# A change to a kernel

A Trainium2 kernel in raw Bass. Each change is traced through the code before it is run; then its result is given, and at the end why.

## The inputs

The reference program's inputs, by name, type and shape:

~~~text
x: float32 [16, 256, 256]
ctx_1024: float32 [16, 256, 256]
mask_BxS2_if1: int32 [16, 256]
L0_attn_w_qkv: float32 [768, 256]
L0_attn_w_proj: float32 [256, 256]
L0_attn_q_norm_w: float32 [16]
L0_attn_k_norm_w: float32 [16]
L0_xattn_Wq: float32 [256, 256]
L0_xattn_Wk: float32 [256, 256]
L0_xattn_Wv: float32 [256, 256]
L0_xattn_Wo: float32 [256, 256]
L0_ffn_routing_token: float32 [256]
L0_ffn_gamma_l: float32 [256]
L0_ffn_w1_l: float32 [128, 256]
L0_ffn_b1_l: float32 [128]
L0_ffn_w2_l: float32 [256, 128]
L0_ffn_b2_l: float32 [256]
L0_ffn_gamma_h: float32 [256]
L0_ffn_w1_h: float32 [1024, 256]
L0_ffn_b1_h: float32 [1024]
L0_ffn_w2_h: float32 [256, 1024]
L0_ffn_b2_h: float32 [256]
~~~

## The kernel

This version passes the check below. Parts that the changes do not touch are left out, as marked.

~~~python
from contextlib import ExitStack
import numpy as np
import concourse.bass as bass
from concourse import mybir
B, T, D, H = 16, 256, 256, 16
HD = D // H
P = 128
TT = T // P
C = D // P
HC = P // HD
TERMS_Q = (0, 0, 0, 1, 1, 2)
TERMS_K = (0, 1, 2, 0, 1, 0)
NPROD = len(TERMS_Q) * HD
ROW_BIAS = NPROD
ROW_MAX = NPROD + 1
K_MAX = ROW_MAX
K_ALL = ROW_MAX + 3
VW = 32
HG = 4
NG = H // HG
FCH = 9
LIGHT = FCH - 1
BIG = -1e30
NORM_EPS, LN_EPS = 1e-6, 1e-5
def build(nc, io):
    f32, bf16, i32 = mybir.dt.float32, mybir.dt.bfloat16, mybir.dt.int32
    ALU, ACT, AX = mybir.AluOpType, mybir.ActivationFunctionType, mybir.AxisListType
    ctx = ExitStack()
    with ctx:
        def sb(name, shape, dt=f32):
            return ctx.enter_context(nc.sbuf_tensor(name, shape, dt))
        def sem(name):
            return ctx.enter_context(nc.semaphore(name))
# ... lines 34 to 45 left out
        xT = sb("xT", [P, C, T]); ctxT = sb("ctxT", [P, C, T]); x1T = sb("x1T", [P, C, T])
        xnT = sb("xnT", [P, C, T])
        x0 = sb("x0", [P, TT, D]); x1c = sb("x1c", [P, TT, D])
# ... lines 49 to 57 left out
        x2b = sb("x2b", [P, TT, D]); rr2 = sb("rr2", [P, TT]); ssm = sb("ssm", [P, TT])
# ... lines 59 to 62 left out
        va = [None] + [sb(f"va{a}", [P, TT, H, VW]) for a in (1, 2)]
        mx = [None] + [sb(f"mx{a}", [P, H, 3]) for a in (1, 2)]
        nm = [None] + [sb(f"nm{a}", [P, TT, H]) for a in (1, 2)]
        nr = [None] + [sb(f"nr{a}", [P, TT, H]) for a in (1, 2)]
        mp = [None] + [sb(f"mp{a}", [P, TT, 3, H], bf16) for a in (1, 2)]
        mT = [None] + [sb(f"mT{a}", [3 * H, T], bf16) for a in (1, 2)]
        pr = sb("pr", [P, 2 * HG, 3 * P])
        oT = [None] + [sb(f"oT{a}", [P, NG, T]) for a in (1, 2)]
        rden = [None] + [sb(f"rden{a}", [P, TT, H]) for a in (1, 2)]
        on = [None] + [sb(f"on{a}", [P, TT, D]) for a in (1, 2)]
        onT = [None] + [sb(f"onT{a}", [P, C, T]) for a in (1, 2)]
        g = sb("g", [P, FCH, T])
        nd = [None] + [[nc.dram_tensor(f"nd{a}{s}", [3, C, P, T], bf16) for s in "qk"] for a in (1, 2)]
        md = [None] + [nc.dram_tensor(f"md{a}", [3, H * T], bf16) for a in (1, 2)]
        kb = nc.dram_tensor("kb", [B, T], bf16)
        bank = [ctx.enter_context(nc.psum_tensor(f"bank{i}", [P, 512], f32)) for i in range(8)]
        bankb = [bk[:, :].bitcast(bf16) for bk in bank]
        FFN_BANK, OT_BANK = 7, 6
        MAX_BANK, TOK_BANK, DIM_BANK, PROJ_BANK = (None, 5, 3), (None, 2, 4), (None, 2, 2), (None, 6, 3)
        SPLIT_BANK = (None, (4, 5), (2, 3))
        def two(name):
            return [None, sem(name + "1"), sem(name + "2")]
        s_weights = sem("weights_loaded"); s_const = sem("consts_ready"); s_setup = sem("setup_step")
        s_kb = sem("keybias_stored"); s_pool = sem("pool_step")
        s_xT = sem("xT_loaded"); s_ctxT = sem("ctxT_loaded"); s_x0 = sem("x0_loaded")
        s_qk1 = sem("qk1_ready"); s_sq = sem("squares_ready"); s_ss = sem("dve_ss"); s_rr = sem("rr_ready"); s_ms = sem("meansq_ready")
        s_qn = sem("qn_ready"); s_rot = sem("pool_rot"); s_rope = sem("rope_ready")
        s_v = two("v_ready"); s_va = two("va_ready")
        s_nat = two("nat_ready"); s_hi = two("hi_ready"); s_rest = two("dve_rest"); s_mid = two("dve_mid")
        s_split = two("split_ready"); s_nd = [None] + [[sem(f"nat_stored{a}{s}") for s in "qk"] for a in (1, 2)]; s_stk = two("stack_loaded")
        s_s = two("scores_ready"); s_mx = two("max_ready"); s_nm = two("dve_nm"); s_mp = two("maxparts_ready")
        s_mt = two("maxT_ready"); s_mT = two("maxT_copied"); s_md = two("max_stored"); s_ml = two("max_loaded")
        s_st = two("scoresT_ready"); s_exp = two("exp_ready"); s_prob = two("probs_ready")
        s_pv = two("out_ready"); s_oT = two("outT_copied"); s_ott = two("outtok_ready")
        s_rd = two("dve_rden"); s_on = two("on_ready"); s_ont = two("onT_ready"); s_onT = two("onT_copied")
        s_o = [None, sem("proj1_ready"), sem("proj2_ready"), sem("ffn_ready")]
        s_y = [None] + [sem(f"dve_y{a}") for a in (1, 2, 3)]
# ... lines 100 to 104 left out
        s_x1t = sem("x1T_ready"); s_x1T = sem("x1T_copied")
        s_ss2 = sem("ss2_ready"); s_sc2 = sem("scale2_ready"); s_ssm = sem("ssm_ready"); s_xn = sem("xn_ready")
        s_xnt = sem("xnT_ready"); s_xnT = sem("xnT_copied"); s_x2b = sem("x2b_ready"); s_x1c = sem("x1c_ready"); s_new = sem("dve_newton")
        s_h = sem("hidden_ready"); s_g = sem("gelu_ready"); s_out = sem("out_stored")
        def wait(eng, s, value):
            if isinstance(value, int) and value <= 0:
                return
            eng.wait_ge(s, value)
        def wait_apart(eng, *waits):
            waits = [(s, v if isinstance(v, int) else eng.to_reg(v)) for s, v in waits]
            eng.wait_ge(s_const, 1)
            for s, value in waits:
                wait(eng, s, value)
        def live(b):
            return not isinstance(b, int) or 0 <= b < B
        def iterations(step, eng):
            for i in range(-1, 4):
                step(i)
            with eng.Fori(4, B - 2) as i:
                step(i)
            for i in range(B - 2, B + 3):
                step(i)
        block = ctx.enter_context(nc.Block())
        @block.sync
        def _(sp):
            def load(dst, src, s):
                sp.dma_start(dst, src).then_inc(s, 16)
# ... lines 132 to 147 left out
            def stacks(a, b):
                for nth, s in enumerate((None, (0, 1), (1, 0))[a]):
                    wait_apart(sp, (s_split[a], 2 * b + nth + 1))
                    wait_apart(sp, (s_stk[a], NSTK[a] * 16 * b))
                    load(nd[a][s].ap().rearrange("p c r t -> r (p c) t"),
                         nat[a][s][:, :, :].rearrange("r p (c t) -> r (p c) t", c=C), s_nd[a][s])
                wait_apart(sp, (s_pv[a], NG * b))
                if a == 2:
                    load(stk[2][1][ROW_BIAS:ROW_BIAS + 1, :, :],
# ... lines 157 to 162 left out
            def maxima(a, b):
                wait_apart(sp, (s_mT[a], b + 1))
                wait_apart(sp, (s_ml[a], 16 * b))
                load(md[a].ap().rearrange("p (h t) -> (p h) t", h=H), mT[a][:, :], s_md[a])
                wait_apart(sp, (s_md[a], 16 * (b + 1)))
                load(stk[a][0][ROW_MAX:ROW_MAX + 3, :, :], md[a].ap().rearrange("p (h t) -> p h t", h=H), s_ml[a])
            def tokens(dram, b):
                return dram[bass.ds(b, 1)].rearrange("o (t p) d -> p (o t) d", p=P)
            def dims(dram, b):
                return dram[bass.ds(b, 1)].rearrange("o (c p) t -> p (o c) t", p=P)
            NSTK = [0, 2 * len(TERMS_Q), 2 * len(TERMS_Q) + 1]
            def step(i):
                if live(i):
                    wait_apart(sp, (s_y[1], i))
                    load(x0[:, :, :], tokens(io["x"], i), s_x0)
                    maxima(1, i)
                if live(i - 1):
                    stacks(2, i - 1)
                if live(i):
                    wait_apart(sp, (s_v[2], i))
                    load(ctxT[:, :, :], dims(io["ctxT"], i), s_ctxT)
                if live(i - 3):
                    wait_apart(sp, (s_x[3], TT * (i - 2)))
                    load(tokens(io["out"], i - 3), xo[3][:, :, :], s_out)
                if live(i - 1):
                    maxima(2, i - 1)
                if live(i + 1):
                    stacks(1, i + 1)
                if live(i + 2):
                    wait_apart(sp, (s_v[1], i + 2))
                    load(xT[:, :, :], dims(io["xT"], i + 2), s_xT)
# ... lines 194 to 201 left out
        def _(pe):
            def mm(out, lhsT, rhs, start, stop, check=False):
                return nc.tensor.matmul(out, lhsT, rhs, start=start, stop=stop, skip_group_check=check)
            def tok_proj(out, src, t, w, lo, n):
                for c in range(C):
                    last = mm(out, src[:, c, t * P:(t + 1) * P], w[:, c, lo:lo + n], c == 0, c == C - 1)
                return last
            def dim_proj(out, w, lo, src):
                for c in range(C):
                    last = mm(out, w[:, c, lo:lo + P], src[:, c, :], c == 0, c == C - 1)
                return last
            def four_transposes(k, src):
                for c in range(C):
                    for t in range(TT):
                        last = nc.tensor.transpose(bank[k][:, c * T + t * P:c * T + (t + 1) * P],
                                                   src[:, t, c * P:(c + 1) * P], idf[:, :])
                return last
            def qk1(b):
                pe.wait_ge(s_xT, 16 * (b + 1))
                for t in range(TT):
                    tok_proj(bank[(1, 4)[t]][:, :], xT, t, wqk1, 0, 2 * D).then_inc(s_qk1, 1)
            def v1(b):
                for t in range(TT):
                    last = tok_proj(bank[0][:, t * D:(t + 1) * D], xT, t, wv1, 0, D)
                last.then_inc(s_v[1], 1)
            def transpose_x1(b):
                pe.wait_ge(s_x[1], TT * (b + 1))
                four_transposes(6, xo[1]).then_inc(s_x1t, 1)
            def qkv2(b):
                pe.wait_ge(s_ctxT, 16 * (b + 1))
                wait(pe, s_y[2], b)
                for c in range(C):
                    last = dim_proj(bank[3][:, c * T:(c + 1) * T], wk2, c * P, ctxT)
                last.then_inc(s_nat[2], 1)
                for t in range(TT):
                    last = tok_proj(bank[0][:, t * D:(t + 1) * D], ctxT, t, wv2, 0, D)
                last.then_inc(s_v[2], 1)
                pe.wait_ge(s_x1T, b + 1)
                for c in range(C):
                    last = dim_proj(bank[2][:, c * T:(c + 1) * T], wq2, c * P, x1T)
                last.then_inc(s_nat[2], 1)
            def transpose_xn(b):
                pe.wait_ge(s_xn, TT * (b + 1))
                four_transposes(5, xn).then_inc(s_xnt, 1)
            def hidden(b, j):
                k = 4 + j % 2
                if j == 0:
                    pe.wait_ge(s_xnT, b + 1)
                    if live(b + 3):
                        pe.wait_ge(s_qn, TT * (b + 4))
                elif j >= 2:
                    pe.wait_ge(s_g, FCH * b + j - 1)
                dim_proj(bank[k][:, 0:T], w1, j * P, xnT).then_inc(s_h, 1)
            def transpose_qk1(b):
                pe.wait_ge(s_rope, TT * (b + 1))
                wait(pe, s_g, FCH * (b - 2))
                for s in range(2):
                    four_transposes(4 + s, qr[:, :, s * D:(s + 1) * D]).then_inc(s_nat[1], 1)
            def scores(a, b, h):
                if h == 0:
                    pe.wait_ge(s_stk[a], 16 * (12 if a == 1 else 13) * (b + 1))
                    pe.wait_ge(s_va[a], b + 1)
                if h == 1 and a == 2 and live(b + 2):
                    pe.wait_ge(s_qn, TT * (b + 2) + 1)
                if h >= 2:
                    pe.wait_ge(s_mx[a], H * b + h - 1)
                k = h % 2
                q, kk = stk[a]
                blocks = bank[k][:, 0:3 * P].rearrange("p (k t) -> p k t", k=3)
                mm(blocks[:, 0:3:2, :], idb[:, :], cmask[:, :, :], True, False, True)
                mm(bank[k][:, 0:P], q[0:K_MAX, h, 0:P], kk[0:K_MAX, h, 0:P], False, False, True)
                mm(bank[k][:, P:3 * P], q[0:K_MAX, h, P:T], kk[0:K_MAX, h, :], False, True, True).then_inc(s_s[a], 1)
            def transpose_max(a, b):
                wait_apart(pe, (s_mp[a], b + 1))
                for t in range(TT):
                    last = nc.tensor.transpose(bankb[MAX_BANK[a]][0:3 * H, t * P:(t + 1) * P], mp[a][:, t, :, :], idb[:, :])
                last.then_inc(s_mt[a], 1)
            def scores_t(a, b, h):
                if h == 0:
                    pe.wait_ge(s_ml[a], 16 * (b + 1))
                    if a == 1:
                        wait(pe, s_rest[2], 2 * b)
                k = 2 + h % 2
                if h >= 2:
                    pe.wait_ge(s_exp[a], H * b + h - 1)
                q, kk = stk[a]
                mm(bank[k][:, 0:T], kk[0:K_ALL, h, 0:P], q[0:K_ALL, h, :], True, True)
                mm(bank[k][:, T:3 * P], kk[0:K_ALL, h, P:T], q[0:K_ALL, h, P:T], True, True).then_inc(s_st[a], 1)
            def values(a, b, gr):
                pe.wait_ge(s_prob[a], H * b + HG * (gr + 1))
                if gr == 0 and a == 2 and live(b + 1):
                    pe.wait_ge(s_y[1], b + 2)
                if gr > 0:
                    pe.wait_ge(s_oT[a], NG * b + gr)
                for key in range(2):
                    for j in range(HG):
                        h = HG * gr + j
                        out = bank[OT_BANK][VW * j:VW * (j + 1), :]
                        if key == 0:
                            mm(out[:, 0:T], va[a][:, 0, h, :], pr[:, h % (2 * HG), 0:T], True, False, True)
                        else:
                            last = mm(out[:, P:T], va[a][:, 1, h, :], pr[:, h % (2 * HG), T:3 * P], False, True, True)
                last.then_inc(s_pv[a], 1)
            def out_tokens(a, b):
                pe.wait_ge(s_oT[a], NG * (b + 1))
                for t in range(TT):
                    for gr in range(NG):
                        last = nc.tensor.transpose(bank[TOK_BANK[a] + t][:, gr * P:(gr + 1) * P],
                                                   oT[a][:, gr, t * P:(t + 1) * P], idf[:, :])
                    last.then_inc(s_ott[a], 1)
            def out_dims(a, b):
                pe.wait_ge(s_on[a], TT * (b + 1))
                four_transposes(DIM_BANK[a], on[a]).then_inc(s_ont[a], 1)
            def out_proj(a, b):
                pe.wait_ge(s_onT[a], b + 1)
                for t in range(TT):
                    last = tok_proj(bank[PROJ_BANK[a]][:, t * D:(t + 1) * D], onT[a], t, (None, wo1, wo2)[a], 0, D)
                last.then_inc(s_o[a], 1)
            def ffn_out(b, t, j):
                if t == 0 and j == 0:
                    wait(pe, s_y[3], b)
                if t == 0:
                    pe.wait_ge(s_g, FCH * b + j + 1)
                last = mm(bank[FFN_BANK][:, t * D:(t + 1) * D], g[:, j, t * P:(t + 1) * P], w2[:, j, :],
                          j == 0, j == FCH - 1)
                if t == TT - 1 and j == FCH - 1:
                    last.then_inc(s_o[3], 1)
            def phase(heads, others):
                for h in range(H + 1):
                    for other in others.get(h, []):
                        other()
                    if heads and h < H:
                        heads(h)
            def step(i):
                s, c, f, l = i, i - 1, i - 2, i - 3
                out2 = {2: [lambda: out_tokens(2, f)], 7: [lambda: out_dims(2, f)],
                        12: [lambda: out_proj(2, f)]} if live(f) else {}
                phase((lambda h: scores(1, s, h)) if live(s) else None, out2)
                if live(s):
                    transpose_max(1, s)
                if live(c):
                    transpose_x1(c)
                    qkv2(c)
                if live(i + 1):
                    qk1(i + 1)
                others = {}
                for j in range(FCH):
                    if live(l):
                        others.setdefault(2 * j if j < 8 else H - 1, []).append(lambda j=j: ffn_out(l, 1, j))
                if live(f):
                    others.setdefault(9, []).append(lambda: transpose_xn(f))
                if live(s):
                    for gr in range(NG):
                        others.setdefault(min(HG * gr + HG + 2, H), []).append(lambda gr=gr: values(1, s, gr))
                phase((lambda h: scores_t(1, s, h)) if live(s) else None, others)
                others = {}
                if live(s):
                    others = {3: [lambda: out_tokens(1, s)], 7: [lambda: out_dims(1, s)],
                              11: [lambda: out_proj(1, s)]}
                if live(f):
                    for j in range(FCH):
                        others.setdefault(1 + 3 * j // 2, []).append(lambda j=j: hidden(f, j))
                phase((lambda h: scores(2, c, h)) if live(c) else None, others)
                if live(c):
                    transpose_max(2, c)
                if live(i + 1):
                    transpose_qk1(i + 1)
                    v1(i + 1)
                others = {}
                if live(f):
                    for j in range(FCH):
                        others.setdefault(0 if j < 5 else 3 * (j - 5) + 1, []).append(lambda j=j: ffn_out(f, 0, j))
                if live(c):
                    for gr in range(NG):
                        others.setdefault(min(HG * gr + HG + 2, H), []).append(lambda gr=gr: values(2, c, gr))
                phase((lambda h: scores_t(2, c, h)) if live(c) else None, others)
            pe.wait_ge(s_weights, 16 * N_WEIGHTS)
            pe.wait_ge(s_const, 1)
            pe.wait_ge(s_setup, N_SETUP)
            iterations(step, pe)
        @block.scalar
        def _(act):
            def copy(out, in_):
                return nc.scalar.activation(out, in_, ACT.Copy)
            def copy_v(a, b):
                act.wait_ge(s_v[a], b + 1)
                wait(act, s_pv[a], NG * b)
                copy(va[a][:, :, :, 0:HD], bank[0][:, :].rearrange("p (t h d) -> p t h d", t=TT, h=H))\
                    .then_inc(s_va[a], 1)
            def copy_dims(dst, k):
                return copy(dst[:, :, :], bank[k][:, :].rearrange("p (c t) -> p c t", c=C))
            def copy_out(a, b):
                act.wait_ge(s_ont[a], b + 1)
                copy_dims(onT[a], DIM_BANK[a]).then_inc(s_onT[a], 1)
            def exponentials(a, b, h):
                act.wait_ge(s_st[a], H * b + h + 1)
                if h >= 2 * HG:
                    act.wait_ge(s_pv[a], NG * b + h // HG - 1)
                else:
                    if a == 1:
                        wait(act, s_pv[2], NG * (b - 1) - 1 + h // HG)
                    elif live(b + 1):
                        act.wait_ge(s_pv[1], NG * (b + 2) - 1 + h // HG)
                    else:
                        act.wait_ge(s_pv[2], NG * b - 1 + h // HG)
                nc.scalar.activation(pr[:, h % (2 * HG), :], bank[2 + h % 2][:, 0:3 * P], ACT.Exp, scale=HD ** -0.5)\
                    .then_inc(s_exp[a], 1)
            def step(i):
                s, c, f = i, i - 1, i - 2
                if live(f):
                    copy_out(2, f)
                if live(c):
                    act.wait_ge(s_x1t, c + 1)
                    wait(act, s_nat[2], 2 * c)
                    copy_dims(x1T, 6).then_inc(s_x1T, 1)
                    high_part(2, c, 1, 0)
                    copy_v(2, c)
                    high_part(2, c, 0, 1)
                if live(f):
                    norms(f)
                if live(i + 1):
                    b = i + 1
                    for t in range(TT):
                        act.wait_ge(s_qk1, TT * b + t + 1)
                        wait(act, s_ss, TT * b)
                        nc.scalar.activation(sq[:, t, :], bank[(1, 4)[t]][:, :], ACT.Square).then_inc(s_sq, 1)
                for h in range(H):
                    if h == 11 and live(f):
                        act.wait_ge(s_xnt, f + 1)
                        wait(act, s_h, FCH * f)
                        copy_dims(xnT, 5).then_inc(s_xnT, 1)
                    if live(s):
                        exponentials(1, s, h)
                for j in range(FCH):
                    if live(f):
                        act.wait_ge(s_h, FCH * f + j + 1)
                        if j == 0:
                            wait(act, s_o[3], f)
                        nc.scalar.activation(g[:, j, :], bank[4 + j % 2][:, 0:T], ACT.Gelu, bias=b1[:, j:j + 1])\
                            .then_inc(s_g, 1)
                    if j == 4 and live(s):
                        copy_out(1, s)
                if live(i + 1):
                    high_part(1, i + 1, 0, 0)
                    high_part(1, i + 1, 1, 1)
                    copy_v(1, i + 1)
                if live(c):
                    for h in range(H):
                        exponentials(2, c, h)
            def norms(b):
                wait(act, s_ssm, b)
                for t in range(TT):
                    act.wait_ge(s_x[2], TT * b + t + 1)
                    nc.scalar.activation(sq2[:, t, :], xo[2][:, t, :], ACT.Square,
                                         accum_out=ss2[:, t:t + 1]).then_inc(s_ss2, 1)
            def high_part(a, b, s, nth):
                act.wait_ge(s_nat[a], 2 * b + nth + 1)
                wait(act, s_nd[a][s], 16 * b)
                copy(nat[a][s][:, 0, :], bank[SPLIT_BANK[a][s]][:, :]).then_inc(s_hi[a], 1)
            act.wait_ge(s_weights, 16 * N_WEIGHTS)
            iterations(step, act)
        @block.vector
        def _(dve):
            V = nc.vector
            def split(a, b, s, nth):
                dve.wait_ge(s_hi[a], 2 * b + nth + 1)
                n = nat[a][s]
                V.tensor_tensor(rest[a][s][:, :], bank[SPLIT_BANK[a][s]][:, :], n[:, 0, :], ALU.subtract)\
                    .then_inc(s_rest[a], 1)
                dve.wait_ge(s_rest[a], 2 * b + nth + 1)
                V.tensor_copy(n[:, 1, :], rest[a][s][:, :]).then_inc(s_mid[a], 1)
                dve.wait_ge(s_mid[a], 2 * b + nth + 1)
                V.tensor_tensor(n[:, 2, :], rest[a][s][:, :], n[:, 1, :], ALU.subtract).then_inc(s_split[a], 1)
            def maxima(a, b, between):
                for h in range(H):
                    if h in between:
                        between[h]()
                    dve.wait_ge(s_s[a], H * b + h + 1)
                    V.tensor_reduce(mx[a][:, h, :], bank[h % 2][:, 0:3 * P].rearrange("p (k t) -> p k t", k=3),
                                    AX.X, ALU.max, negate=True).then_inc(s_mx[a], 1)
                dve.wait_ge(s_mx[a], H * (b + 1))
                V.tensor_copy(nm[a][:, 0, :], mx[a][:, :, 0])
                V.tensor_tensor(nm[a][:, 1, :], mx[a][:, :, 1], mx[a][:, :, 2], ALU.min).then_inc(s_nm[a], 1)
                dve.wait_ge(s_nm[a], 4 * b + 1)
                wait(dve, s_mt[a], b)
                V.tensor_copy(mp[a][:, :, 0, :], nm[a][:, :, :]).then_inc(s_nm[a], 1)
                dve.wait_ge(s_nm[a], 4 * b + 2)
                V.tensor_tensor(nr[a][:, :, :], nm[a][:, :, :], mp[a][:, :, 0, :], ALU.subtract).then_inc(s_nm[a], 1)
                dve.wait_ge(s_nm[a], 4 * b + 3)
                V.tensor_copy(mp[a][:, :, 1, :], nr[a][:, :, :]).then_inc(s_nm[a], 1)
                dve.wait_ge(s_nm[a], 4 * b + 4)
                V.tensor_tensor(mp[a][:, :, 2, :], nr[a][:, :, :], mp[a][:, :, 1, :], ALU.subtract).then_inc(s_mp[a], 1)
            def max_t(a, b):
                dve.wait_ge(s_mt[a], b + 1)
                wait(dve, s_md[a], 16 * b)
                V.tensor_copy(mT[a][:, :], bankb[MAX_BANK[a]][0:3 * H, 0:T]).then_inc(s_mT[a], 1)
            def out_t(a, b, gr):
                dve.wait_ge(s_pv[a], NG * b + gr + 1)
                wait(dve, s_ott[a], TT * b)
                V.tensor_copy(oT[a][:, gr, :], bank[OT_BANK][:, 0:T]).then_inc(s_oT[a], 1)
            def normalise_heads(a, b):
                for t in range(TT):
                    dve.wait_ge(s_ott[a], TT * b + t + 1)
                    o = bank[TOK_BANK[a] + t][:, :].rearrange("p (h w) -> p h w", w=VW)
                    V.reciprocal(rden[a][:, t, :], o[:, :, HD]).then_inc(s_rd[a], 1)
                    dve.wait_ge(s_rd[a], TT * b + t + 1)
                    wait(dve, s_ont[a], b)
                    V.tensor_tensor(on[a][:, t, :].rearrange("p (h d) -> p h d", d=HD), o[:, :, 0:HD],
                                    rden[a][:, t, :].rearrange("p (h o) -> p h o", o=1).to_broadcast([P, H, HD]),
                                    ALU.mult).then_inc(s_on[a], 1)
            def layer_norm(a, b, k, resid):
                dve.wait_ge(s_o[a], b + 1)
                wait(dve, s_x[a], TT * b)
                V.tensor_tensor(y[a][:, :, :], bank[k][:, :].rearrange("p (t d) -> p t d", t=TT), resid[:, :, :], ALU.add)\
                    .then_inc(s_y[a], 1)
                dve.wait_ge(s_y[a], b + 1)
                for t in range(TT):
                    V.bn_stats(st[a][:, t, :], y[a][:, t, :]).then_inc(s_bn[a], 1)
                for t in range(TT):
                    wait_apart(dve, (s_bn[a], TT * b + t + 1))
                    V.bn_aggr(mv[a][:, t, :], st[a][:, t, :]).then_inc(s_mv[a], 1)
                dve.wait_ge(s_mv[a], TT * (b + 1))
                wait(dve, s_rs[a], b)
                V.tensor_scalar(ve[a][:, :], mv[a][:, :, 1], LN_EPS, None, ALU.add).then_inc(s_ve[a], 1)
                dve.wait_ge(s_rs[a], b + 1)
                if a == 1:
                    wait(dve, s_x1t, b)
                    wait(dve, s_x1c, b)
                elif a == 2:
                    wait(dve, s_x2b, b)
                else:
                    wait(dve, s_out, 16 * b)
                for t in range(TT):
                    V.tensor_scalar(xo[a][:, t, :], y[a][:, t, :], mv[a][:, t, 0:1], rstd[a][:, t:t + 1],
                                    ALU.subtract, ALU.mult).then_inc(s_x[a], 1)
            def scale2(b):
                dve.wait_ge(s_ss2, TT * (b + 1))
                wait(dve, s_sc2, b)
                V.tensor_scalar(ssm[:, :], ss2[:, :], 1e-24, None, ALU.max).then_inc(s_ssm, 1)
                dve.wait_ge(s_sc2, b + 1)
                wait(dve, s_xnt, b)
                for t in range(TT):
                    V.tensor_scalar(xn[:, t, :], xo[2][:, t, :], rr2[:, t:t + 1], None, ALU.mult).then_inc(s_xn, 1)
            def scaled_qk(b):
                for t in range(TT):
                    dve.wait_ge(s_sq, TT * b + t + 1)
                    V.tensor_reduce(ss[:, t, :], sq[:, t, :].rearrange("p (h d) -> p h d", d=HD), AX.X, ALU.add)\
                        .then_inc(s_ss, 1)
                dve.wait_ge(s_ss, TT * (b + 1))
                n = NEWTON * b
                V.tensor_scalar(ms[:, :, :], ss[:, :, :], 1.0 / HD, NORM_EPS, ALU.mult, ALU.add).then_inc(s_new, 1)
                dve.wait_ge(s_new, n + 1)
                V.tensor_scalar(nt[:, :, :].bitcast(i32), ms[:, :, :].bitcast(i32), 1, None, ALU.logical_shift_right)\
                    .then_inc(s_new, 1)
                dve.wait_ge(s_new, n + 2)
                V.tensor_scalar(rr[:, :, :].bitcast(i32), nt[:, :, :].bitcast(i32), -1.0, float(0x5F3759DF),
                                ALU.mult, ALU.add).then_inc(s_new, 1)
                for k in range(3):
                    dve.wait_ge(s_new, n + 3 * k + 3)
                    V.tensor_tensor(nt[:, :, :], rr[:, :, :], rr[:, :, :], ALU.mult).then_inc(s_new, 1)
                    dve.wait_ge(s_new, n + 3 * k + 4)
                    V.scalar_tensor_tensor(out=nt[:, :, :], in0=ms[:, :, :], scalar=-0.5, in1=nt[:, :, :],
                                           op0=ALU.mult, op1=ALU.mult).then_inc(s_new, 1)
                    dve.wait_ge(s_new, n + 3 * k + 5)
                    V.scalar_tensor_tensor(out=rr[:, :, :], in0=nt[:, :, :], scalar=1.5, in1=rr[:, :, :],
                                           op0=ALU.add, op1=ALU.mult).then_inc(s_new, 1)
                dve.wait_ge(s_new, n + NEWTON)
                for t in range(TT):
                    wait(dve, s_rope, TT * b)
                    V.tensor_tensor(qn[:, t, :].rearrange("p (h d) -> p h d", d=HD),
                                    bank[(1, 4)[t]][:, :].rearrange("p (h d) -> p h d", d=HD),
                                    rr[:, t, :].rearrange("p (h o) -> p h o", o=1).to_broadcast([P, 2 * H, HD]),
                                    ALU.mult).then_inc(s_qn, 1)
            def step(i):
                s, c, f, l = i, i - 1, i - 2, i - 3
                if live(s):
                    maxima(1, s, {2: lambda: normalise_heads(2, f)} if live(f) else {})
                    max_t(1, s)
                elif live(f):
                    normalise_heads(2, f)
                if live(f):
                    dve.wait_ge(s_x1c, f + 1)
                    layer_norm(2, f, PROJ_BANK[2], x1c)
                if live(c):
                    split(2, c, 1, 0)
                if live(f):
                    scale2(f)
                if live(c):
                    split(2, c, 0, 1)
                if live(i + 1):
                    scaled_qk(i + 1)
                if live(s):
                    for gr in range(NG):
                        out_t(1, s, gr)
                if live(l):
                    dve.wait_ge(s_x2b, l + 1)
                    layer_norm(3, l, FFN_BANK, x2b)
                if live(c):
                    maxima(2, c, {3: lambda: normalise_heads(1, s)} if live(s) else {})
                    max_t(2, c)
                elif live(s):
                    normalise_heads(1, s)
                if live(i + 1):
                    split(1, i + 1, 0, 0)
                    split(1, i + 1, 1, 1)
                if live(s):
                    dve.wait_ge(s_x0, 16 * (s + 1))
                    layer_norm(1, s, PROJ_BANK[1], x0)
                if live(c):
                    for gr in range(NG):
                        out_t(2, c, gr)
            dve.wait_ge(s_kb, 16)
            V.tensor_copy(maskf[:, :], maski[:, :]).then_inc(s_setup, 1)
            dve.wait_ge(s_setup, 1)
            V.tensor_scalar(maskf[:, :], maskf[:, :], 0.0, None, ALU.is_equal).then_inc(s_setup, 1)
            dve.wait_ge(s_setup, 2)
            V.tensor_scalar(maskb[:, :], maskf[:, :], BIG, None, ALU.mult).then_inc(s_setup, 1)
            for a in (1, 2):
                for s in range(2):
                    V.memset(stk[a][s][ROW_BIAS:K_ALL, :, :], 1.0).then_inc(s_setup, 1)
# ... lines 622 to 630 left out
            for t in range(TT):
                for s in range(2):
# ... lines 633 to 635 left out
                    V.scalar_tensor_tensor(out=ropeS[:, t, s, 0:h2], in0=cs[:, t, 1, :], scalar=-1.0,
                                           in1=nw[:, s, h2:HD], op0=ALU.mult, op1=ALU.mult).then_inc(s_setup, 1)
                    V.tensor_tensor(ropeS[:, t, s, h2:HD], cs[:, t, 1, :], nw[:, s, 0:h2], ALU.mult).then_inc(s_setup, 1)
            iterations(step, dve)
        @block.gpsimd
        def _(pool):
            G = nc.gpsimd
            h2 = HD // 2
            def power(out, base, done, ready, b):
                pool.wait_ge(ready, b + 1)
                w = out.shape[-1]
                G.tensor_tensor(out, base, half_[:, 0, 0:w] if len(out.shape) == 2 else half_[:, :, :], ALU.pow)\
                    .then_inc(done, 1)
            def rotate(b):
                for t in range(TT):
                    n = TT * b + t
                    pool.wait_ge(s_qn, n + 1)
                    wait(pool, s_nat[1], 2 * b)
                    four = "p (s h f d) -> p s h f d"
                    qv = qn[:, t, :].rearrange(four, s=2, h=H, f=2)
                    rv = rot[:, t, :].rearrange(four, s=2, h=H, f=2)
                    for s in range(2):
# ... lines 658 to 660 left out
                        for half in range(2):
                            last = G.tensor_tensor(rv[:, s, :, half, :], qv[:, s, :, 1 - half, :],
                                                   ropeS[:, t, s:s + 1, half * h2:(half + 1) * h2]
                                                   .to_broadcast([P, H, h2]), ALU.mult)
                    last.then_inc(s_rot, 1)
                    pool.wait_ge(s_rot, n + 1)
                    G.tensor_tensor(qr[:, t, :], qr[:, t, :], rot[:, t, :], ALU.add).then_inc(s_rope, 1)
            def mask_probs(a, b):
                for h in range(H):
                    wait_apart(pool, (s_exp[a], H * b + h + 1))
                    slot = pr[:, h % (2 * HG), :].rearrange("p (k t) -> p k t", t=P)[:, 0:3:2, :]
                    G.affine_select(out=slot, in_=slot, compare_op=ALU.is_ge, fill=0.0, base=0,
                                    pattern=[[0, 2], [1, P]], channel_multiplier=-1).then_inc(s_prob[a], 1)
            def step(i):
                s, c, f, l = i, i - 1, i - 2, i - 3
                if live(f):
                    power(rstd[2][:, :], ve[2][:, :], s_rs[2], s_ve[2], f)
                    power(rr2[:, :], ssm[:, :], s_sc2, s_ssm, f)
                if live(c):
                    wait_apart(pool, (s_x[1], TT * (c + 1)), (s_y[2], c))
                    G.tensor_copy(x1c[:, :, :], xo[1][:, :, :]).then_inc(s_x1c, 1)
                if live(s):
                    mask_probs(1, s)
                if live(l):
                    power(rstd[3][:, :], ve[3][:, :], s_rs[3], s_ve[3], l)
                if live(i + 1):
                    rotate(i + 1)
                if live(f):
                    pool.wait_ge(s_x[2], TT * (f + 1))
                    wait(pool, s_y[3], f)
                    G.tensor_tensor(x2b[:, :, :], xo[2][:, :, :],
                                    b2sum[:, :].rearrange("p (o d) -> p o d", o=1).to_broadcast([P, TT, D]),
                                    ALU.add).then_inc(s_x2b, 1)
                if live(s):
                    power(rstd[1][:, :], ve[1][:, :], s_rs[1], s_ve[1], s)
                if live(c):
                    mask_probs(2, c)
# ... lines 698 to 702 left out
            for a in (1, 2):
                G.memset(va[a][:, :, :, :], 0.0).then_inc(s_pool, 1)
            pool.wait_ge(s_pool, 5)
            for m in (idf, idb):
                G.affine_select(out=m[:, :], in_=m[:, :], compare_op=ALU.not_equal, fill=1.0, base=0,
                                pattern=[[-1, P]], channel_multiplier=1)
            diag = cmask[:, :, :]
            G.affine_select(out=diag, in_=diag, compare_op=ALU.is_ge, fill=BIG, base=0,
                            pattern=[[0, 2], [-1, P]], channel_multiplier=1)
            for a in (1, 2):
                last = G.memset(va[a][:, :, :, HD:HD + 1], 1.0)
            last.then_inc(s_const, 1)
            pool.wait_ge(s_setup, N_SETUP)
            iterations(step, pool)
NEWTON = 3 + 3 * 3
N_WEIGHTS = 17
N_SETUP = 3 + 5 + 4 + 1 + TT * 2 * 4
def kernel(**inputs):
    import numpy as _np
    import concourse.bacc as _bacc
    from concourse import mybir as _mybir
    from concourse.bass_utils import run_bass_kernel_spmd as _run
    a = {k: _np.asarray(v) for k, v in inputs.items()}
    half = HD // 2
    freqs = _np.float32(32.0) ** (-_np.arange(0, HD, 2, dtype=_np.float32) / _np.float32(HD))
    angle = _np.arange(T, dtype=_np.float32)[:, None] * freqs[None, :].astype(_np.float32)
    arrays = {
        "x": a["x"], "xT": a["x"].transpose(0, 2, 1), "ctxT": a["ctx_1024"].transpose(0, 2, 1),
        "mask": a["mask_BxS2_if1"],
        "wqk1": a["L0_attn_w_qkv"][:2 * D].T, "wv1": a["L0_attn_w_qkv"][2 * D:].T, "wo1": a["L0_attn_w_proj"].T,
        "wq2": a["L0_xattn_Wq"], "wk2": a["L0_xattn_Wk"], "wv2": a["L0_xattn_Wv"], "wo2": a["L0_xattn_Wo"],
        "w1h": a["L0_ffn_w1_h"].T, "w1l": a["L0_ffn_w1_l"].T, "w2h": a["L0_ffn_w2_h"].T, "w2l": a["L0_ffn_w2_l"].T,
        "b1h": a["L0_ffn_b1_h"].reshape(FCH - 1, P).T, "b1l": a["L0_ffn_b1_l"].reshape(1, P).T,
# ... lines 736 to 742 left out
    for name, value in arrays.items():
        value = _np.ascontiguousarray(value)
        feed[f"in_{name}"] = value
        io[name] = nc.dram_tensor(f"in_{name}", value.shape, _mybir.dt.from_np(value.dtype), kind="ExternalInput").ap()
    io["out"] = nc.dram_tensor("out_x", (B, T, D), _mybir.dt.float32, kind="ExternalOutput").ap()
# ... lines 748 to 751 left out
~~~

## The check

Each version is built for the chip and then run in the instruction-level simulator with its race detector on. The run must end, and the outputs must be finite and agree with the reference within bounds. A version can fail by a data race, a semaphore race, a deadlock, NaN or inf, wrong values, a read of memory that it has not written, or a refusal by the build. The simulator fills memory that was never written with NaN and refuses most reads of bytes that still belong to an earlier tile.

## Change 1, to the kernel above

~~~diff
--- before.py
+++ after.py
@@ -78,7 +78,9 @@
         bank = [ctx.enter_context(nc.psum_tensor(f"bank{i}", [P, 512], f32)) for i in range(8)]
         bankb = [bk[:, :].bitcast(bf16) for bk in bank]
         FFN_BANK, OT_BANK = 7, 6
-        MAX_BANK, TOK_BANK, DIM_BANK, PROJ_BANK = (None, 5, 3), (None, 2, 4), (None, 2, 2), (None, 6, 3)
+        MAX_BANK, TOK_BANK, DIM_BANK, PROJ_BANK = (None, 5, 2), (None, 2, 4), (None, 2, 2), (None, 3, 3)
+        V_BANK = (None, 1, 0)
+        S_BANKS, ST_BANKS = (0, 1, 6), (2, 3, 0)
         SPLIT_BANK = (None, (4, 5), (2, 3))
         def two(name):
             return [None, sem(name + "1"), sem(name + "2")]
@@ -222,19 +224,20 @@
                     tok_proj(bank[(1, 4)[t]][:, :], xT, t, wqk1, 0, 2 * D).then_inc(s_qk1, 1)
             def v1(b):
                 for t in range(TT):
-                    last = tok_proj(bank[0][:, t * D:(t + 1) * D], xT, t, wv1, 0, D)
+                    last = tok_proj(bank[V_BANK[1]][:, t * D:(t + 1) * D], xT, t, wv1, 0, D)
                 last.then_inc(s_v[1], 1)
             def transpose_x1(b):
                 pe.wait_ge(s_x[1], TT * (b + 1))
                 four_transposes(6, xo[1]).then_inc(s_x1t, 1)
-            def qkv2(b):
+            def k2(b):
                 pe.wait_ge(s_ctxT, 16 * (b + 1))
                 wait(pe, s_y[2], b)
                 for c in range(C):
                     last = dim_proj(bank[3][:, c * T:(c + 1) * T], wk2, c * P, ctxT)
                 last.then_inc(s_nat[2], 1)
-                for t in range(TT):
-                    last = tok_proj(bank[0][:, t * D:(t + 1) * D], ctxT, t, wv2, 0, D)
+            def vq2(b):
+                for t in range(TT):
+                    last = tok_proj(bank[V_BANK[2]][:, t * D:(t + 1) * D], ctxT, t, wv2, 0, D)
                 last.then_inc(s_v[2], 1)
                 pe.wait_ge(s_x1T, b + 1)
                 for c in range(C):
@@ -260,12 +263,15 @@
             def scores(a, b, h):
                 if h == 0:
                     pe.wait_ge(s_stk[a], 16 * (12 if a == 1 else 13) * (b + 1))
-                    pe.wait_ge(s_va[a], b + 1)
+                if h == 1 and a == 1:
+                    pe.wait_ge(s_va[1], b + 1)
                 if h == 1 and a == 2 and live(b + 2):
                     pe.wait_ge(s_qn, TT * (b + 2) + 1)
-                if h >= 2:
-                    pe.wait_ge(s_mx[a], H * b + h - 1)
-                k = h % 2
+                if h == 2 and live((b - 2, b + 1)[a - 1]):
+                    pe.wait_ge(s_oT[3 - a], NG * (b - 1, b + 2)[a - 1])
+                if h >= 3:
+                    pe.wait_ge(s_mx[a], H * b + h - 2)
+                k = S_BANKS[h % 3]
                 q, kk = stk[a]
                 blocks = bank[k][:, 0:3 * P].rearrange("p (k t) -> p k t", k=3)
                 mm(blocks[:, 0:3:2, :], idb[:, :], cmask[:, :, :], True, False, True)
@@ -281,16 +287,18 @@
                     pe.wait_ge(s_ml[a], 16 * (b + 1))
                     if a == 1:
                         wait(pe, s_rest[2], 2 * b)
-                k = 2 + h % 2
-                if h >= 2:
-                    pe.wait_ge(s_exp[a], H * b + h - 1)
+                if h == 1 and a == 2 and live(b + 1):
+                    pe.wait_ge(s_y[1], b + 2)
+                k = ST_BANKS[h % 3]
+                if h == 2 and a == 1:
+                    wait(pe, s_va[2], b)
+                if h >= 3:
+                    pe.wait_ge(s_exp[a], H * b + h - 2)
                 q, kk = stk[a]
                 mm(bank[k][:, 0:T], kk[0:K_ALL, h, 0:P], q[0:K_ALL, h, :], True, True)
                 mm(bank[k][:, T:3 * P], kk[0:K_ALL, h, P:T], q[0:K_ALL, h, P:T], True, True).then_inc(s_st[a], 1)
             def values(a, b, gr):
                 pe.wait_ge(s_prob[a], H * b + HG * (gr + 1))
-                if gr == 0 and a == 2 and live(b + 1):
-                    pe.wait_ge(s_y[1], b + 2)
                 if gr > 0:
                     pe.wait_ge(s_oT[a], NG * b + gr)
                 for key in range(2):
@@ -337,11 +345,13 @@
                 out2 = {2: [lambda: out_tokens(2, f)], 7: [lambda: out_dims(2, f)],
                         12: [lambda: out_proj(2, f)]} if live(f) else {}
                 phase((lambda h: scores(1, s, h)) if live(s) else None, out2)
+                if live(c):
+                    transpose_x1(c)
+                    k2(c)
                 if live(s):
                     transpose_max(1, s)
                 if live(c):
-                    transpose_x1(c)
-                    qkv2(c)
+                    vq2(c)
                 if live(i + 1):
                     qk1(i + 1)
                 others = {}
@@ -362,15 +372,16 @@
                     for j in range(FCH):
                         others.setdefault(1 + 3 * j // 2, []).append(lambda j=j: hidden(f, j))
                 phase((lambda h: scores(2, c, h)) if live(c) else None, others)
+                if live(i + 1):
+                    transpose_qk1(i + 1)
                 if live(c):
                     transpose_max(2, c)
                 if live(i + 1):
-                    transpose_qk1(i + 1)
                     v1(i + 1)
                 others = {}
                 if live(f):
                     for j in range(FCH):
-                        others.setdefault(0 if j < 5 else 3 * (j - 5) + 1, []).append(lambda j=j: ffn_out(f, 0, j))
+                        others.setdefault(0 if j < FILL_M2 else 3 * (j - FILL_M2) + 1, []).append(lambda j=j: ffn_out(f, 0, j))
                 if live(c):
                     for gr in range(NG):
                         others.setdefault(min(HG * gr + HG + 2, H), []).append(lambda gr=gr: values(2, c, gr))
@@ -386,14 +397,20 @@
             def copy_v(a, b):
                 act.wait_ge(s_v[a], b + 1)
                 wait(act, s_pv[a], NG * b)
-                copy(va[a][:, :, :, 0:HD], bank[0][:, :].rearrange("p (t h d) -> p t h d", t=TT, h=H))\
+                copy(va[a][:, :, :, 0:HD], bank[V_BANK[a]][:, :].rearrange("p (t h d) -> p t h d", t=TT, h=H))\
                     .then_inc(s_va[a], 1)
             def copy_dims(dst, k):
                 return copy(dst[:, :, :], bank[k][:, :].rearrange("p (c t) -> p c t", c=C))
             def copy_out(a, b):
                 act.wait_ge(s_ont[a], b + 1)
                 copy_dims(onT[a], DIM_BANK[a]).then_inc(s_onT[a], 1)
+            def copy_group(a, b, gr):
+                act.wait_ge(s_pv[a], NG * b + gr + 1)
+                wait(act, s_ott[a], TT * b)
+                copy(oT[a][:, gr, :], bank[OT_BANK][:, 0:T]).then_inc(s_oT[a], 1)
             def exponentials(a, b, h):
+                if h % HG == 0 and h >= 2 * HG:
+                    copy_group(a, b, h // HG - 2)
                 act.wait_ge(s_st[a], H * b + h + 1)
                 if h >= 2 * HG:
                     act.wait_ge(s_pv[a], NG * b + h // HG - 1)
@@ -404,8 +421,11 @@
                         act.wait_ge(s_pv[1], NG * (b + 2) - 1 + h // HG)
                     else:
                         act.wait_ge(s_pv[2], NG * b - 1 + h // HG)
-                nc.scalar.activation(pr[:, h % (2 * HG), :], bank[2 + h % 2][:, 0:3 * P], ACT.Exp, scale=HD ** -0.5)\
+                nc.scalar.activation(pr[:, h % (2 * HG), :], bank[ST_BANKS[h % 3]][:, 0:3 * P], ACT.Exp, scale=HD ** -0.5)\
                     .then_inc(s_exp[a], 1)
+                if h == H - 1:
+                    copy_group(a, b, NG - 2)
+                    copy_group(a, b, NG - 1)
             def step(i):
                 s, c, f = i, i - 1, i - 2
                 if live(f):
@@ -477,7 +497,7 @@
                     if h in between:
                         between[h]()
                     dve.wait_ge(s_s[a], H * b + h + 1)
-                    V.tensor_reduce(mx[a][:, h, :], bank[h % 2][:, 0:3 * P].rearrange("p (k t) -> p k t", k=3),
+                    V.tensor_reduce(mx[a][:, h, :], bank[S_BANKS[h % 3]][:, 0:3 * P].rearrange("p (k t) -> p k t", k=3),
                                     AX.X, ALU.max, negate=True).then_inc(s_mx[a], 1)
                 dve.wait_ge(s_mx[a], H * (b + 1))
                 V.tensor_copy(nm[a][:, 0, :], mx[a][:, :, 0])
@@ -495,10 +515,6 @@
                 dve.wait_ge(s_mt[a], b + 1)
                 wait(dve, s_md[a], 16 * b)
                 V.tensor_copy(mT[a][:, :], bankb[MAX_BANK[a]][0:3 * H, 0:T]).then_inc(s_mT[a], 1)
-            def out_t(a, b, gr):
-                dve.wait_ge(s_pv[a], NG * b + gr + 1)
-                wait(dve, s_ott[a], TT * b)
-                V.tensor_copy(oT[a][:, gr, :], bank[OT_BANK][:, 0:T]).then_inc(s_oT[a], 1)
             def normalise_heads(a, b):
                 for t in range(TT):
                     dve.wait_ge(s_ott[a], TT * b + t + 1)
@@ -590,9 +606,6 @@
                     split(2, c, 0, 1)
                 if live(i + 1):
                     scaled_qk(i + 1)
-                if live(s):
-                    for gr in range(NG):
-                        out_t(1, s, gr)
                 if live(l):
                     dve.wait_ge(s_x2b, l + 1)
                     layer_norm(3, l, FFN_BANK, x2b)
@@ -607,9 +620,6 @@
                 if live(s):
                     dve.wait_ge(s_x0, 16 * (s + 1))
                     layer_norm(1, s, PROJ_BANK[1], x0)
-                if live(c):
-                    for gr in range(NG):
-                        out_t(2, c, gr)
             dve.wait_ge(s_kb, 16)
             V.tensor_copy(maskf[:, :], maski[:, :]).then_inc(s_setup, 1)
             dve.wait_ge(s_setup, 1)
@@ -714,6 +724,7 @@
             last.then_inc(s_const, 1)
             pool.wait_ge(s_setup, N_SETUP)
             iterations(step, pool)
+FILL_M2 = 5
 NEWTON = 3 + 3 * 3
 N_WEIGHTS = 17
 N_SETUP = 3 + 5 + 4 + 1 + TT * 2 * 4
~~~

### Trace

1. Hunks in order.
 - Bank tables: MAX_BANK[2] 3→2, PROJ_BANK[1] 6→3; new V_BANK (1, 0), S_BANKS (0, 1, 6), ST_BANKS (2, 3, 0).
 - `v1` writes bank 1; `qkv2` is cut into `k2` (bank 3) and `vq2` (banks 0 and 2).
 - `scores`: three-bank rotation, looser `s_mx` wait, `s_va[1]` at h 1, `s_oT` at h 2.
 - `scores_t`: three banks; `s_y[1]` moved here from `values`; `s_va[2]` wait at h 2.
 - PE step: `transpose_x1` and `k2` now precede `transpose_max(1, s)`; `transpose_qk1` precedes `transpose_max(2, c)`.
 - FILL_M2 = 5 replaces the literal 5.
 - ScalarE: `copy_v` bank, `copy_group` inside `exponentials`, and the exp source bank.
 - VectorE: the reduce's bank; `out_t` and its calls removed.

2. New names. V_BANK, S_BANKS and ST_BANKS are defined in `build` before use. FILL_M2 is a module global, set before `kernel` runs. No SBUF growth. `copy_group` is a ScalarE PSUM read to SBUF, and the Trainium skill's PSUM page allows that engine to read PSUM. The waits of `out_t` (`s_pv`, `s_ott`) go with it into `copy_group`.

3. Does `copy_group` stall ScalarE? For a = 1, b = 0: before exp 8 it waits `s_pv[1]` ≥ 1. `values` gr 0 is issued at position 6 and needs `s_prob` 4, from exps 0 to 3. Before exp 12 it waits `s_pv` ≥ 2; gr 1 sits at position 10, needs 8 probabilities and `s_oT` ≥ 1, which was given before exp 8. gr 2 at position 14 needs 12 probabilities and `s_oT` ≥ 2, given before exp 12. gr 3 at position 16 needs `s_oT` ≥ 3, given by the `NG - 2` copy after exp 15. `scores_t` h 15 waits exp count 13. No cycle inside this phase.

4. Step i = -1. `qk1(0)` fills banks 1 and 4; `transpose_qk1(0)` waits `s_rope` ≥ 2, which follows the reads for `qn`; then `v1(0)` overwrites bank 1. The PE wait `pe.wait_ge(s_rope, TT * (b + 1))` closes that reuse of bank 1.

5. Step i = 0, s = 0. `scores(1, 0, 1)` on bank 1 waits `s_va[1]` ≥ 1, after ScalarE reads V there. h 3 on bank 0 waits `s_mx` ≥ 1, so head 0 is reduced; h 15 waits 13, so heads 0 to 12 are reduced. No `transpose_x1` here (c = -1). `transpose_max(1, 0)` waits `s_mp[1]` ≥ 1, which follows all 16 reductions, so `qk1(1)` on bank 1 is safe. `scores_t` then uses banks 2, 3, 0 after `s_ml`, and out_tokens takes banks 2 and 3 after `s_oT[1]` ≥ 4, following all the exps. These reuses hold.

6. Step i = 1, s = 1, c = 0, f = -1. Heads on bank 6 are 2, 5, 8, 11, 14. The PE order is now scores(1, 1, 0..15), then `transpose_x1(0)`, whose body is `pe.wait_ge(s_x[1], TT * (b + 1))` and `four_transposes(6, xo[1])`. Is the reduction of head 14 out of bank 6 finished by then?
 - The last `s_mx` wait on PE is head 15's: 16 + 15 - 2 = 29, meaning heads 0 to 12 of batch 1. Head 14's reduction would need 31.
 - `s_x[1]` ≥ 2 comes from `layer_norm(1, 0)`, which VectorE issued in step 0, before `maxima(1, 1)`. It orders nothing here.
 - No item of `others` lies between (f is not live).
 So PE writes bank 6 with no wait on VectorE's `tensor_reduce` of head 14 from the same bank. In the old order `transpose_max(1, s)` stood before `transpose_x1`, and its `s_mp[a]` wait covered all reductions. The read and the write are unordered, over the same partitions and columns. The skill's PSUM page says two engines on one bank and quadrant at once raise a collision and give wrong data. VectorE lags: head 15's matmuls are released as head 12's reduction ends, with heads 13 and 14 still to reduce, so the overlap is real.

7. Same step, `k2(0)`: `wait(pe, s_y[2], 0)` returns at once. Bank 3 was last read by `layer_norm(1, 0)`, whose `s_x[1]` has been awaited. So `k2` in step 1 is safe.

8. Step i = 2, c = 1, f = 0: `k2(1)` waits `s_y[2]` ≥ 1. That increment comes from `layer_norm(2, 0, ...)` on VectorE. The VectorE step runs `maxima(1, 2, ...)`, `max_t(1, 2)`, and only then `layer_norm(2, 0)`. `max_t` waits `s_mt[1]` ≥ 3, given by `transpose_max(1, 2)`, which PE now issues after `k2(1)`. PE waits for VectorE and VectorE for PE. Nothing else increments `s_y[2]` or `s_mt[1]`. That is a cycle, certain if step 2 is reached.

9. Remaining places. Moving `transpose_qk1` before `transpose_max(2, c)`: it waits `s_rope` and `s_g`. The `s_qn` increments come from `scaled_qk(i + 1)`, before `maxima(2, c)` in VectorE order, and the rotation on GpSimd precedes `mask_probs(2, c)`; no cycle. Banks 4 and 5 were last read by the gelus. The `s_g` wait there is `FCH * (b - 2)` = 9(i - 1), covering gelus through batch f = i - 2, hence closed. `v1` on bank 1 follows the `s_mp[2]` wait when c is live. `scores(2)` h 2 on bank 6 waits `s_oT[1]` ≥ 4(b + 2), the groups of batch s, which are copied after the last exp. `scores_t(2)` h 1 on bank 3 waits `s_y[1]` ≥ b + 2, the consumer of `out_proj(1, s)`. The three-bank turns in the scores_t phase are covered.

10. Ranking. Two faults come from the same move: the unordered overwrite of bank 6 in step 1, and the cycle among `k2`, `max_t` and `transpose_max` in step 2. Both lie on every schedule, and the overwrite comes one step earlier, while the simulator's race detector is on. The forecast is a data race on bank 6 between `transpose_x1` and head 14's reduction; a hang is what remains if that were not reported.

Verdict before the run: it fails with a data race (chance of passing: 2 in 100).

### Result

The version failed with a data race.

~~~text
PsumBankConflict: PSUM bank conflict (core 0): DVE READ(bank6) and the earlier PE WRITE(bank6) both use PSUM bank 6, partitions 0-31, and nothing orders them: the earlier instruction is PE instruction #214 and engine DVE is only synchronized with PE instructions through #207.
Prior Instruction I-1005 :  PE Matmult out=[dt.float32@bank6_set+384:[[512, 128], [1, 128]]] in=[dt.float32@idf_set:[[128, 128], [1, 128]], dt.float32@x1_set+384:[[512, 128], [1, 128]]] start_tensor_calc=True stop_tensor_calc=True is_transpose=True tile_size=(128, 128) tile_position=(0, 0)  update:S[x1T_ready]++1
Current Instruction I-5557 : DVE TensorReduce wait:S[scores_ready1]>=31 out=[dt.float32@mx1_set+42:[[48, 128], [1, 3]]] in=[dt.float32@bank6_set:[[512, 128], [128, 3], [1, 128]]] op=AluOpType.max axis=AxisListType.X negate=True  update:S[max_ready1]++1
~~~

## Trying a fix

Step 6 found it: `scores_ready1`>=31 and `mx1_set+42` are batch 1's head 14, and I-1005 is a `transpose_x1(0)` write to bank 6. `transpose_x1` must await count 31 of `s_mx[1]`. Step 8's cycle remains, so `k2` must follow `transpose_max(1, s)`.

~~~diff
--- before.py
+++ after.py
@@ -347,9 +347,11 @@
                 phase((lambda h: scores(1, s, h)) if live(s) else None, out2)
                 if live(c):
+                    if live(s):
+                        pe.wait_ge(s_mx[1], H * s + H - 1)
                     transpose_x1(c)
-                    k2(c)
                 if live(s):
                     transpose_max(1, s)
                 if live(c):
+                    k2(c)
                     vq2(c)
                 if live(i + 1):
~~~

Count H * s + H - 1 includes head 14's reduction, the last on bank 6, and VectorE reaches it without `transpose_x1`. Head 15's uncounted increment comes later on the same engine. With `k2` behind `transpose_max(1, s)`, `max_t` can finish and `layer_norm(2, f)` can give `s_y[2]`. The other bank turns, recounted at the first and last batches, close. The remaining risk is a fault behind these two, or one in left-out lines; a pass is likely. Chance of passing: 88 in 100.

The patched version passed the check.

The run confirms the patch as a whole; neither of its two edits was tested alone, the step 8 cycle never ran, and no chip ran the patched version. It cures the fault, giving up only `k2`'s place ahead of `transpose_max(1, s)`. Two words in the cause are too strong: "must await" (the `s_mp[1]` wait would also serve) and "must follow" (VectorE could instead issue `layer_norm(2, f)` before `max_t(1, s)`).

## Why change 1 failed

The deciding rule is from the Trainium skill's PSUM page: two engines on one bank and quadrant must be ordered, since the hardware does not arbitrate. Before the change, `scores` used only `bank[h % 2]`, so bank 6 held no scores, and the `s_mp` wait came first as well. A chip could meet the fault too: a collision on overlap, and a reduction issued after the overwrite reads transposed data (not run).

The trace in hindsight. Step 6 decided it, with the right bank, head, wait value (29 against 31) and missing `s_mp` wait; the message confirms the bank, the head and the missing order, and the code gives the wait values.

One detail in step 9 is false: "the groups of batch s, which are copied after the last exp". Only groups 2 and 3 are; groups 0 and 1 are copied before exps 8 and 12, as step 3 says. The wait's conclusion stands. The sentence in step 9 that banks 4 and 5 "were last read by the gelus" holds only where `f` is live: before step 2 `scaled_qk` is the last reader of bank 4, and in steps 0 and 1 `max_t(1, s)` is the last reader of bank 5. The `s_rope` wait covers both, so that conclusion stands too.

The cycle in step 8 recounts correctly from the code, but the race stopped the failing version before it was reached, so it was not run.

To carry over. When a change adds a PSUM bank to a rotation or moves a write of one of its banks ahead of a step whose wait drained the rotation, count which reads of the last trips the remaining waits cover.
